# A change to a kernel

A Trainium2 kernel in Tile for eight cores. Each change is traced through the code before it is run; then its result is given, and at the end why.

## The inputs

From the reference program:

~~~python
kernel_name = 'mk_sandwich_d1_jaxref_r4_d1c13b'
_drawn_inputs = setup_float32
def setup_float32(seed: int=0):
    np.random.seed(seed)
    _w = jnp.asarray
    def _L0_attn_setup():
        import jax, jax.numpy as jnp
        import numpy as np
        EMBED_DIM = 512
        NUM_HEADS = 16
        HEAD_DIM = EMBED_DIM // NUM_HEADS
        WINDOW = 128
        THETA = 10000.0
        def _rope_cos_sin(seq_len, dim, dtype):
            inv_freq = 1.0 / THETA ** (jnp.arange(0, dim, 2, dtype=jnp.float32) / dim)
            t = jnp.arange(seq_len, dtype=jnp.float32)
            angles = t[:, None] * inv_freq[None, :]
            angles = jnp.repeat(angles, 2, axis=-1)
            return (jnp.cos(angles).astype(dtype), jnp.sin(angles).astype(dtype))
        def _rotate_half(x):
            x2 = x.reshape(*x.shape[:-1], x.shape[-1] // 2, 2)
            rot = jnp.stack([-x2[..., 1], x2[..., 0]], axis=-1)
            return rot.reshape(x.shape)
        key = jax.random.key(0)
        k1, k2, k3, k4 = jax.random.split(key, 4)
        x = jax.random.normal(k1, (2, 512, EMBED_DIM), dtype=jnp.float32)
        scale = 1.0 / np.sqrt(EMBED_DIM)
        W_qkv = jax.random.normal(k2, (EMBED_DIM, 3 * EMBED_DIM), dtype=jnp.float32) * scale
        W_out = jax.random.normal(k3, (EMBED_DIM, EMBED_DIM), dtype=jnp.float32) * scale
        b_out = jax.random.normal(k4, (EMBED_DIM,), dtype=jnp.float32) * 0.01
        return {'x': x, 'W_qkv': W_qkv, 'W_out': W_out, 'b_out': b_out}
    _L0_attn_in = _L0_attn_setup()
    def _L0_ffn_setup():
        import jax, jax.numpy as jnp
        import numpy as np
        D_MODEL = 512
        D_EXPERT = 2048
        EPS = 1e-08
        def ternary_quant(w):
            scale = jnp.mean(jnp.abs(w)) + EPS
            q = jnp.clip(jnp.round(w / scale), -1.0, 1.0) * scale
            return w + jax.lax.stop_gradient(q - w)
        key = jax.random.key(0)
        k_x, k_up, k_gate, k_down = jax.random.split(key, 4)
        std_in = 1.0 / np.sqrt(D_MODEL)
        std_exp = 1.0 / np.sqrt(D_EXPERT)
        return {'x': jax.random.normal(k_x, (4, 512, D_MODEL), dtype=jnp.float32), 'W_up': jax.random.normal(k_up, (D_EXPERT, D_MODEL), dtype=jnp.float32) * std_in, 'W_gate': jax.random.normal(k_gate, (D_EXPERT, D_MODEL), dtype=jnp.float32) * std_in, 'W_down': jax.random.normal(k_down, (D_MODEL, D_EXPERT), dtype=jnp.float32) * std_exp}
    _L0_ffn_in = _L0_ffn_setup()
    _d = {'L0_attn_x': _L0_attn_in['x'], 'L0_attn_W_qkv': _L0_attn_in['W_qkv'], 'L0_attn_W_out': _L0_attn_in['W_out'], 'L0_attn_b_out': _L0_attn_in['b_out'], 'L0_ffn_W_up': _L0_ffn_in['W_up'], 'L0_ffn_W_gate': _L0_ffn_in['W_gate'], 'L0_ffn_W_down': _L0_ffn_in['W_down']}
    _x0 = _d['L0_attn_x']
    _d['L0_attn_x'] = jax.random.normal(jax.random.fold_in(jax.random.key(0), 1), (2, 2048, 512), dtype=_x0.dtype)
    del _x0
    return _d
def setup_float32(seed=0):
    import zlib
    import numpy as np
    out = dict(_drawn_inputs(seed))
    spreads = {}
    factors = {}
    for name, (base, spread) in spreads.items():
        noise = np.random.default_rng([zlib.crc32(name.encode()), seed]).standard_normal(out[name].shape)
        drawn = base * np.exp(spread * noise) if base else spread * noise
        out[name] = jnp.asarray(drawn.astype(out[name].dtype))
    for name, factor in factors.items():
        out[name] = (out[name] * factor).astype(out[name].dtype)
    return out
def setup_inputs():
    return {k: jnp.asarray(v).astype(jnp.bfloat16) for k, v in setup_float32(0).items()}
~~~

## The kernel

This version passes the check below. Lines that stand in the diff are not repeated here, as marked.

~~~python
import numpy as np
# ... lines 2 to 14 stand in the diff
        "L0_ffn_W_up": (c, None),
        "L0_ffn_W_gate": (c, None),
        "L0_ffn_W_down": (None, c),
    }
def _tables():
    bf = ml_dtypes.bfloat16
    inv = 1.0 / 10000.0 ** (np.arange(0, 32, 2, dtype=np.float32) / 32)
    rc = np.zeros((8, 128, 1280), np.float32)
    dim = np.arange(128) % 32
    for p in range(8):
        pos = (p % 4) * 512 - 128 + np.arange(640)
        pos = np.maximum(pos, 0).astype(np.float32)
        ang = pos[None, :] * inv[dim // 2][:, None]
        rc[p, :, :640] = np.cos(ang)
        rc[p, :, 640:] = np.sin(ang)
    qi = np.arange(128)[:, None]
    kj = np.arange(128)[None, :]
    m = np.zeros((128, 256), np.float32)
    m[:, :128] = np.where(kj >= qi, 0, -1e30)
    m[:, 128:] = np.where(kj <= qi, 0, -1e30)
    mk = np.zeros((8, 128, 384), np.float32)
    for p in range(8):
        mk[p, :, :256] = m
        if p % 4 == 0:
            mk[p, :, :128] = -1e30
            mk[p, :, 256:] = -1e30
    ident = np.eye(128, dtype=np.float32)
    rot = np.zeros((128, 128), np.float32)
# ... lines 43 to 117 stand in the diff
        sall = P.tile([1, 8, 3], F32, name="sall")
        nc.vector.tensor_copy(out=smine[:], in_=pb[0:1, 0:3])
        with tc.collective(replica_groups=G8, shared_outs=[sall[:]], sems=1) as cc:
            (recv,) = cc.sems
# ... lines 122 to 128 stand in the diff
        rs1 = P.tile([128, 5], F32, name="rs1")
# ... lines 130 to 146 stand in the diff
        nc.vector.tensor_reduce(out=tot[:], in_=pb[:, 0:24].rearrange("p (r c) -> p c r", r=8), axis=AX, op=ALU.add)
        scl = P.tile([128, 3], F32, name="scl")
        nc.vector.tensor_scalar(out=scl[:], in0=tot[:], scalar1=1.0 / (2048 * 512), scalar2=1e-8, op0=ALU.mult, op1=ALU.add)
        hp = P.tile([128, 3], F32, name="hp")
# ... lines 151 to 217 stand in the diff
                                        (WUG[1][:].rearrange("p r a b c -> p r (a b c)"), stg_ug[:, 1].rearrange("p a b c -> p (a b c)")),
                                        (WD[:].rearrange("p r a b -> p r (a b)"), stg_d[:].rearrange("p a b -> p (a b)")))):
                cc.remote_dma_broadcast_einops(d, s, remote_sem=ss[i], repeat="R p f -> S p R f")
# ... lines 221 to 371 stand in the diff
~~~

## The check

Each version is built for the chip and then run in the instruction-level simulator with its race detector on. The run must end, and the outputs must be finite and agree with the reference within bounds. A version can fail by a data race, a semaphore race, a deadlock, NaN or inf, wrong values, a read of memory that it has not written, or a refusal by the build. The simulator fills memory that was never written with NaN and refuses most reads of bytes that still belong to an earlier tile. Tile gives a tile its slot at its first write; tiles of one tag take their slots in the order in which the code first writes them, while other ready work may be reordered; a deadlock over slots is found when the kernel is built.

## Change 1, to the kernel above

~~~diff
--- before.py
+++ after.py
@@ -2,13 +2,22 @@
 import ml_dtypes
 from contextlib import ExitStack
 from concourse import bass, mybir
+from concourse.libnrt import (
+    TRN2_NUM_CORES_PER_NODE,
+    PhysicalAddress,
+    get_dma_mask_from_physical,
+    logical_to_physical_core_id,
+)
+from concourse.kernels.custom_comms.operand import DstId, remote_transfer
 BF = mybir.dt.bfloat16
 F32 = mybir.dt.float32
+I32 = mybir.dt.int32
 ALU = mybir.AluOpType
 AF = mybir.ActivationFunctionType
 AX = mybir.AxisListType.X
 EPS = 1e-5
 SC = 1.0 / float(np.sqrt(32.0))
+SAFE = 60.0
 def input_shard_spec():
     c = ("core_a", "core_b", "hbm")
     return {
@@ -43,75 +52,86 @@
     for i in range(0, 128, 2):
         rot[i + 1, i] = -1.0
         rot[i, i + 1] = 1.0
-    cst = np.concatenate([ident, rot, m], axis=1)
+    hb = np.zeros((128, 32), np.float32)
+    for i in range(128):
+        hb[i, i // 32] = 1.0
+    cst = np.concatenate([ident, rot, m, hb], axis=1)
     return rc.astype(bf), mk.astype(bf), cst.astype(bf)
 def kernel(tc, ins, outs):
     nc = tc.nc
     x = ins["L0_attn_x"][:, :, :].rearrange("b s d -> (b s) d")
     out = outs[0][:, :, :].rearrange("b s d -> (b s) d")
     rc_np, mk_np, cst_np = _tables()
-    rc_d = nc.inline_tensor(rc_np, name="rope_tab_v1")
-    mk_d = nc.inline_tensor(mk_np, name="mask_tab_v1")
-    cst_d = nc.inline_tensor(cst_np, name="cst_tab_v1")
+    rc_d = nc.inline_tensor(rc_np, name="rope_tab")
+    mk_d = nc.inline_tensor(mk_np, name="mask_tab")
+    cst_d = nc.inline_tensor(cst_np, name="cst_tab")
     pid = nc.sync.partition_id()
     pida = nc.scalar.partition_id()
     G8 = [list(range(8))]
+    NODE = TRN2_NUM_CORES_PER_NODE
+    phys_of = [[logical_to_physical_core_id(lg, n, trn_type="TRN2") for lg in range(NODE)] for n in range(2)]
     with ExitStack() as st:
         P = st.enter_context(tc.sbuf_pool(name="per", bufs=1))
         W2 = st.enter_context(tc.sbuf_pool(name="w2", bufs=2))
-        W1 = st.enter_context(tc.sbuf_pool(name="w1", bufs=1))
-        W4 = st.enter_context(tc.sbuf_pool(name="w4", bufs=4))
-        PS = st.enter_context(tc.psum_pool(name="ps", bufs=4))
-        PSS = st.enter_context(tc.psum_pool(name="pss", bufs=1))
-        def bank(dt=F32, shape=(128, 512)):
-            return PS.tile(list(shape), dt, tag="b", name="b")
-        xt = P.tile([128, 5, 512], BF, name="xt")
-        halo = (pid * 512 + 3968) % 4096
-        nc.sync.dma_start(out=xt[:, 0, :], in_=x[bass.ds(halo, 128), :])
-        nc.sync.dma_start(
-            out=xt[:, 1:5, :],
-            in_=x[bass.ds(pid * 512, 512), :].rearrange("(n p) d -> p n d", p=128),
-        )
+        W3 = st.enter_context(tc.sbuf_pool(name="w3", bufs=3))
+        PM = st.enter_context(tc.psum_pool(name="pm", bufs=1))
         wu = P.tile([128, 2, 512], BF, name="wu")
         wg = P.tile([128, 2, 512], BF, name="wg")
         wd = P.tile([128, 4, 256], BF, name="wd")
         nc.scalar.dma_start(out=wu[:], in_=ins["L0_ffn_W_up"][:, :].rearrange("(n p) d -> p n d", p=128))
         nc.scalar.dma_start(out=wg[:], in_=ins["L0_ffn_W_gate"][:, :].rearrange("(n p) d -> p n d", p=128))
         nc.scalar.dma_start(out=wd[:], in_=ins["L0_ffn_W_down"][:, :].rearrange("(n p) d -> p n d", p=128))
-        cst = P.tile([128, 512], BF, name="cst")
+        xt = P.tile([128, 5, 512], BF, name="xt")
+        halo = (pid * 512 + 3968) % 4096
+        nc.sync.dma_start(
+            out=xt[:, 1:5, :],
+            in_=x[bass.ds(pid * 512, 512), :].rearrange("(n p) d -> p n d", p=128),
+        )
+        nc.sync.dma_start(out=xt[:, 0, :], in_=x[bass.ds(halo, 128), :])
+        cst = P.tile([128, 544], BF, name="cst")
         nc.sync.dma_start(out=cst[:], in_=cst_d[:, :])
-        ident, rotm, maskg = cst[:, 0:128], cst[:, 128:256], cst[:, 256:512]
-        wqkv = P.tile([128, 4, 1536], BF, name="wqkv")
-        nc.sync.dma_start(out=wqkv[:], in_=ins["L0_attn_W_qkv"][:, :].rearrange("(k p) f -> p k f", p=128))
+        ident, rotm, maskg, hbm = cst[:, 0:128], cst[:, 128:256], cst[:, 256:512], cst[:, 512:544]
+        wq_src = ins["L0_attn_W_qkv"][:, :].rearrange("(k p) f -> p k f", p=128)
+        wqkv = [P.tile([128, 4, 384], BF, name=f"wqkv{a}") for a in range(4)]
         rc = P.tile([128, 1280], BF, name="rc")
+        mk = P.tile([128, 384], BF, name="mk")
+        nc.sync.dma_start(out=wqkv[0][:], in_=wq_src[:, :, 0:384])
         nc.scalar.dma_start(out=rc[:], in_=rc_d[bass.ds(pida, 1), :, :].rearrange("o p f -> (o p) f"))
-        mk = P.tile([128, 384], BF, name="mk")
-        nc.scalar.dma_start(out=mk[:], in_=mk_d[bass.ds(pida, 1), :, :].rearrange("o p f -> (o p) f"))
+        for a in range(1, 4):
+            nc.sync.dma_start(out=wqkv[a][:], in_=wq_src[:, :, a * 384:(a + 1) * 384])
+        nc.sync.dma_start(out=mk[:], in_=mk_d[bass.ds(pid, 1), :, :].rearrange("o p f -> (o p) f"))
         wout = P.tile([128, 4, 512], BF, name="wout")
         nc.sync.dma_start(out=wout[:], in_=ins["L0_attn_W_out"][:, :].rearrange("(k p) f -> p k f", p=128))
         bout = P.tile([128, 512], BF, name="bout")
-        nc.gpsimd.memset(bout[:], 0.0)
-        nc.scalar.dma_start(out=bout[0:1, :], in_=ins["L0_attn_b_out"][:].rearrange("(o f) -> o f", o=1))
         ones = P.tile([128, 128], BF, name="ones")
-        nc.vector.memset(ones[:], 1.0)
         onesf = P.tile([128, 128], F32, name="onesf")
         nc.vector.memset(onesf[:], 1.0)
+        nc.vector.memset(ones[:], 1.0)
         negh = P.tile([128, 8], F32, name="negh")
         nc.vector.memset(negh[:], -0.5)
         zb = P.tile([128, 1], F32, name="zb")
         nc.vector.memset(zb[:], 0.0)
-        mpad = P.tile([128, 2, 4, 128], BF, name="mpad")
-        nc.gpsimd.memset(mpad[:], 0.0)
+        nc.gpsimd.memset(bout[:], 0.0)
+        nc.sync.dma_start(out=bout[0:1, :], in_=ins["L0_attn_b_out"][:].rearrange("(o f) -> o f", o=1))
+        mpad = P.tile([128, 4, 128], BF, name="mpad")
+        negmT = P.tile([128, 4, 4, 128], BF, name="negmT")
         va = P.tile([128, 5, 16, 33], BF, name="va")
-        nc.gpsimd.memset(va[:], 1.0)
+        nc.vector.memset(va[:, :, :, 32:33], 1.0)
+        nc.vector.memset(negmT[:], 0.0)
         sums = P.tile([128, 3], F32, name="sums")
-        junk = P.tile([128, 1024], BF, name="junk")
+        junk = W2.tile([128, 1024], BF, tag="ta", name="junk")
         nc.vector.tensor_reduce(out=sums[:, 0:1], in_=wu[:].rearrange("p a b -> p (a b)"), axis=AX, op=ALU.add,
                                 apply_absolute_value=True)
         nc.scalar.activation(out=junk[:], in_=wg[:].rearrange("p a b -> p (a b)"), func=AF.Abs, bias=zb[:],
                              accum_out=sums[:, 1:2])
-        nc.vector.tensor_reduce(out=sums[:, 2:3], in_=wd[:].rearrange("p a b -> p (a b)"), axis=AX, op=ALU.add,
-                                apply_absolute_value=True)
+        nc.scalar.activation(out=junk[:], in_=wd[:].rearrange("p a b -> p (a b)"), func=AF.Abs, bias=zb[:],
+                             accum_out=sums[:, 2:3])
+        pst = ExitStack()
+        PS = pst.enter_context(tc.psum_pool(name="ps", bufs=7))
+        def bank(dt=F32, shape=(128, 512)):
+            return PS.tile(list(shape), dt, tag="b", name="b")
+        def mbank(dt=F32, shape=(128, 512)):
+            return PM.tile(list(shape), dt, tag="m", name="m")
         pb = bank()
         nc.tensor.matmul(pb[0:1, 0:3], lhsT=onesf[:, 0:1], rhs=sums[:], start=True, stop=True)
         smine = P.tile([1, 3], F32, name="smine")
@@ -122,7 +142,7 @@
             n = cc.remote_dma_broadcast_einops(sall[:], smine[:], remote_sem=recv, repeat="R p f -> S p R f")
             cc.wait_inc(recv, n or 16, acquire=[sall[:]])
         def stats(src, mv):
-            bs = W4.tile([128, 6], F32, tag="bs", name="bs")
+            bs = W3.tile([128, 6], F32, tag="bs", name="bs")
             nc.vector.bn_stats(out=bs[:], in_=src)
             nc.vector.bn_aggr(out=mv, in_=bs[:])
         mv1 = P.tile([128, 5, 2], F32, name="mv1")
@@ -130,17 +150,18 @@
         xn = P.tile([128, 5, 512], BF, name="xn")
         xnT = P.tile([128, 4, 640], BF, name="xnT")
         ve = P.tile([128, 5], F32, name="ve")
-        for t in range(5):
+        for t in (1, 2, 3, 4, 0):
             stats(xt[:, t, :], mv1[:, t, :])
         nc.vector.tensor_scalar(out=ve[:], in0=mv1[:, :, 1], scalar1=EPS, scalar2=None, op0=ALU.add)
         nc.gpsimd.tensor_tensor(out=rs1[:], in0=ve[:], in1=negh[:, 0:5], op=ALU.pow)
-        for t in range(5):
+        for t in (1, 2, 3, 4, 0):
             nc.vector.tensor_scalar(out=xn[:, t, :], in0=xt[:, t, :], scalar1=mv1[:, t, 0:1], scalar2=rs1[:, t:t + 1],
                                     op0=ALU.subtract, op1=ALU.mult)
             pt = bank(BF)
             for k in range(4):
                 nc.tensor.transpose(pt[:, k * 128:(k + 1) * 128], xn[:, t, k * 128:(k + 1) * 128], ident)
-            nc.vector.tensor_copy(out=xnT[:, :, t * 128:(t + 1) * 128], in_=pt[:].rearrange("p (k c) -> p k c", k=4))
+            nc.scalar.activation(out=xnT[:, :, t * 128:(t + 1) * 128], in_=pt[:].rearrange("p (k c) -> p k c", k=4),
+                                 func=AF.Copy)
         pb = bank()
         nc.tensor.matmul(pb[:, 0:24], lhsT=onesf[0:1, :], rhs=sall[:].rearrange("o r c -> o (r c)"), start=True, stop=True)
         tot = P.tile([128, 3], F32, name="tot")
@@ -151,67 +172,31 @@
         nc.vector.tensor_scalar(out=hp[:], in0=scl[:], scalar1=0.5, scalar2=None, op0=ALU.mult)
         hn = P.tile([128, 3], F32, name="hn")
         nc.vector.tensor_scalar(out=hn[:], in0=scl[:], scalar1=-0.5, scalar2=None, op0=ALU.mult)
+        stg_ug = P.tile([128, 2, 2, 4, 128], BF, name="stg_ug")
+        stg_d = P.tile([128, 2, 512], BF, name="stg_d")
+        for i, wt in enumerate((wu, wg, wd)):
+            A = W2.tile([128, 1024], BF, tag="ta", name="ta")
+            B = W2.tile([128, 1024], BF, tag="tb", name="tb")
+            src = wt[:].rearrange("p a b -> p (a b)")
+            nc.vector.tensor_scalar(out=A[:], in0=src, scalar1=hp[:, i:i + 1], scalar2=None, op0=ALU.is_gt)
+            nc.vector.tensor_scalar(out=B[:], in0=src, scalar1=hn[:, i:i + 1], scalar2=-1.0, op0=ALU.is_ge, op1=ALU.add)
+            for eh in range(2):
+                pb = bank()
+                for k in range(4):
+                    c0 = (eh * 512 + k * 128) if i < 2 else (k * 256 + eh * 128)
+                    for j, M in enumerate((A, B)):
+                        nc.tensor.matmul(pb[:, k * 128:(k + 1) * 128], lhsT=M[:, c0:c0 + 128], rhs=ident,
+                                         start=(j == 0), stop=(j == 1))
+                dst = stg_ug[:, eh, i, :, :].rearrange("p k c -> p (k c)") if i < 2 else stg_d[:, eh, :]
+                nc.scalar.activation(out=dst, in_=pb[:], func=AF.Copy)
         e2 = P.tile([128, 1], F32, name="e2")
         nc.vector.tensor_scalar(out=e2[:], in0=scl[:, 1:2], scalar1=scl[:, 2:3], scalar2=2.0, op0=ALU.mult, op1=ALU.mult)
         nc.vector.reciprocal(out=e2[:], in_=e2[:])
         nc.vector.tensor_scalar(out=e2[:], in0=e2[:], scalar1=scl[:, 0:1], scalar2=None, op0=ALU.mult)
         eps2 = P.tile([128, 1], F32, name="eps2")
         nc.vector.tensor_scalar(out=eps2[:], in0=e2[:], scalar1=e2[:], scalar2=EPS, op0=ALU.mult, op1=ALU.mult)
-        stg_ug = P.tile([128, 2, 2, 4, 128], BF, name="stg_ug")
-        stg_d = P.tile([128, 2, 512], BF, name="stg_d")
-        AB = []
-        for i, wt in enumerate((wu, wg, wd)):
-            A = P.tile([128, 1024], BF, name=f"ta{i}")
-            B = P.tile([128, 1024], BF, name=f"tb{i}")
-            src = wt[:].rearrange("p a b -> p (a b)")
-            nc.vector.tensor_scalar(out=A[:], in0=src, scalar1=hp[:, i:i + 1], scalar2=None, op0=ALU.is_gt)
-            nc.vector.tensor_scalar(out=B[:], in0=src, scalar1=hn[:, i:i + 1], scalar2=-1.0, op0=ALU.is_ge, op1=ALU.add)
-            AB.append((A, B))
-        for eh in range(2):
-            for i in range(2):
-                pb = bank()
-                for k in range(4):
-                    c0 = eh * 512 + k * 128
-                    for j in range(2):
-                        nc.tensor.matmul(pb[:, k * 128:(k + 1) * 128], lhsT=AB[i][j][:, c0:c0 + 128], rhs=ident,
-                                         start=(j == 0), stop=(j == 1))
-                nc.scalar.activation(out=stg_ug[:, eh, i, :, :].rearrange("p k c -> p (k c)"), in_=pb[:], func=AF.Copy)
-        for et in range(2):
-            pb = bank()
-            for dt_ in range(4):
-                c0 = dt_ * 256 + et * 128
-                for j in range(2):
-                    nc.tensor.matmul(pb[:, dt_ * 128:(dt_ + 1) * 128], lhsT=AB[2][j][:, c0:c0 + 128], rhs=ident,
-                                     start=(j == 0), stop=(j == 1))
-            nc.scalar.activation(out=stg_d[:, et, :], in_=pb[:], func=AF.Copy)
         WUG = [P.tile([128, 8, 2, 4, 128], BF, name=f"WUG{h}") for h in range(2)]
         WD = P.tile([128, 8, 2, 512], BF, name="WD")
-        KT = P.tile([128, 4, 640], BF, name="KT")
-        QT = P.tile([128, 4, 512], BF, name="QT")
-        def proj_rope(dst, a, c, t0, n, dcol):
-            pb = bank()
-            for k in range(4):
-                lw = wqkv[:, k, a * 384:(a + 1) * 384].rearrange("p (f c) -> p f c", c=3)[:, :, c]
-                nc.tensor.matmul(pb[:, 0:n], lhsT=lw, rhs=xnT[:, k, t0:t0 + n], start=(k == 0), stop=(k == 3))
-            qb = W4.tile([128, 512], BF, tag="qb", name="qb")
-            nc.scalar.activation(out=qb[:, 0:n], in_=pb[:, 0:n], func=AF.Copy)
-            pr = bank()
-            nc.tensor.matmul(pr[:, 0:n], lhsT=rotm, rhs=qb[:, 0:n], start=True, stop=True)
-            rs = W4.tile([128, 512], BF, tag="rs", name="rs")
-            nc.vector.tensor_tensor(out=rs[:, 0:n], in0=pr[:, 0:n], in1=rc[:, 640 + t0:640 + t0 + n], op=ALU.mult)
-            qc = W4.tile([128, 512], BF, tag="qc", name="qc")
-            nc.vector.tensor_tensor(out=qc[:, 0:n], in0=qb[:, 0:n], in1=rc[:, t0:t0 + n], op=ALU.mult)
-            nc.vector.tensor_tensor(out=dst[:, a, dcol:dcol + n], in0=qc[:, 0:n], in1=rs[:, 0:n], op=ALU.add)
-        for a in range(4):
-            proj_rope(KT, a, 1, 0, 128, 0)
-            proj_rope(KT, a, 1, 128, 512, 128)
-            proj_rope(QT, a, 0, 128, 512, 0)
-        for t in range(5):
-            pb = bank()
-            for k in range(4):
-                rv = wqkv[:, k, :].rearrange("p (f c) -> p f c", c=3)[:, :, 2]
-                nc.tensor.matmul(pb[:], lhsT=xnT[:, k, t * 128:(t + 1) * 128], rhs=rv, start=(k == 0), stop=(k == 3))
-            nc.scalar.activation(out=va[:, t, :, 0:32], in_=pb[:].rearrange("p (h d) -> p h d", d=32), func=AF.Copy)
         with tc.collective(replica_groups=G8, shared_outs=[WUG[0][:], WUG[1][:], WD[:]], sems=3) as cc:
             ss = cc.sems
             for i, (d, s) in enumerate(((WUG[0][:].rearrange("p r a b c -> p r (a b c)"), stg_ug[:, 0].rearrange("p a b c -> p (a b c)")),
@@ -221,151 +206,209 @@
             cc.wait_inc(ss[0], 16, acquire=[WUG[0][:]])
             cc.wait_inc(ss[1], 16, acquire=[WUG[1][:]])
             cc.wait_inc(ss[2], 16, acquire=[WD[:]])
-        x1 = P.tile([128, 4, 512], F32, name="x1")
+        KT = P.tile([128, 4, 640], BF, name="KT")
+        QT = P.tile([128, 4, 512], BF, name="QT")
+        def proj_rope(dst, a, c, t0, n, dcol):
+            pb = bank()
+            for k in range(4):
+                lw = wqkv[a][:, k, :].rearrange("p (f c) -> p f c", c=3)[:, :, c]
+                nc.tensor.matmul(pb[:, 0:n], lhsT=lw, rhs=xnT[:, k, t0:t0 + n], start=(k == 0), stop=(k == 3))
+            qb = W3.tile([128, 512], BF, tag="qb", name="qb")
+            nc.scalar.activation(out=qb[:, 0:n], in_=pb[:, 0:n], func=AF.Copy)
+            pr = bank()
+            nc.tensor.matmul(pr[:, 0:n], lhsT=rotm, rhs=qb[:, 0:n], start=True, stop=True)
+            rs = W3.tile([128, 512], BF, tag="rs", name="rs")
+            nc.vector.tensor_tensor(out=rs[:, 0:n], in0=pr[:, 0:n], in1=rc[:, 640 + t0:640 + t0 + n], op=ALU.mult)
+            qc = W3.tile([128, 512], BF, tag="qc", name="qc")
+            nc.vector.tensor_tensor(out=qc[:, 0:n], in0=qb[:, 0:n], in1=rc[:, t0:t0 + n], op=ALU.mult)
+            nc.vector.tensor_tensor(out=dst[:, a, dcol:dcol + n], in0=qc[:, 0:n], in1=rs[:, 0:n], op=ALU.add)
+        for a in range(4):
+            proj_rope(KT, a, 1, 128, 512, 128)
+            proj_rope(QT, a, 0, 128, 512, 0)
+            proj_rope(KT, a, 1, 0, 128, 0)
+        nmx = P.tile([128, 4], F32, name="nmx")
+        for i, (src, t0, n) in enumerate(((QT, 0, 512), (KT, 128, 512), (KT, 0, 128))):
+            pb = bank()
+            for a in range(4):
+                sq = W2.tile([128, 512], BF, tag="sq", name="sq")
+                nc.vector.tensor_tensor(out=sq[:, 0:n], in0=src[:, a, t0:t0 + n], in1=src[:, a, t0:t0 + n], op=ALU.mult)
+                nc.tensor.matmul(pb[32 * a:32 * a + 32, 0:n], lhsT=hbm, rhs=sq[:, 0:n], start=True, stop=True,
+                                 tile_position=(0, 32 * a))
+            nc.vector.tensor_reduce(out=nmx[:, i:i + 1], in_=pb[:, 0:n], axis=AX, op=ALU.max)
+        nc.vector.tensor_tensor(out=nmx[:, 3:4], in0=nmx[:, 1:2], in1=nmx[:, 2:3], op=ALU.max)
+        viol = P.tile([128, 1], F32, name="viol")
+        nc.vector.tensor_scalar(out=viol[:], in0=nmx[:, 3:4], scalar1=nmx[:, 0:1], scalar2=(SAFE / SC) ** 2,
+                                op0=ALU.mult, op1=ALU.is_gt)
+        pf = bank()
+        nc.tensor.matmul(pf[0:1, 0:1], lhsT=onesf[:, 0:1], rhs=viol[:], start=True, stop=True)
+        flag = P.tile([1, 1], I32, name="flag")
+        nc.vector.tensor_copy(out=flag[:], in_=pf[0:1, 0:1])
+        for t in range(5):
+            pb = bank()
+            for a in range(4):
+                for k in range(4):
+                    rv = wqkv[a][:, k, :].rearrange("p (f c) -> p f c", c=3)[:, :, 2]
+                    nc.tensor.matmul(pb[:, a * 128:(a + 1) * 128], lhsT=xnT[:, k, t * 128:(t + 1) * 128], rhs=rv,
+                                     start=(k == 0), stop=(k == 3))
+            nc.scalar.activation(out=va[:, t, :, 0:32], in_=pb[:].rearrange("p (h d) -> p h d", d=32), func=AF.Copy)
+        pst.close()
+        SS = st.enter_context(tc.psum_pool(name="pss", bufs=1))
+        PF = st.enter_context(tc.psum_pool(name="pf", bufs=2))
+        S = SS.tile([128, 4, 2, 256], F32, name="S")
+        def true_max():
+            nc.vector.memset(mpad[:], 0.0)
+            for b in range(4):
+                mask = mk[:, 0:256] if b == 0 else maskg
+                for a in range(4):
+                    for hh in range(4):
+                        sl = slice(32 * hh, 32 * hh + 32)
+                        nc.tensor.matmul(S[:, hh, a % 2, :], lhsT=QT[sl, a, b * 128:(b + 1) * 128],
+                                         rhs=KT[sl, a, b * 128:b * 128 + 256], start=True, stop=True,
+                                         tile_position=(32 * hh, 0))
+                    sm = W2.tile([128, 4, 256], F32, tag="sm", name="sm", bufs=1)
+                    nc.vector.tensor_tensor(out=sm[:], in0=S[:, :, a % 2, :],
+                                            in1=mask.rearrange("p (o k) -> p o k", o=1).to_broadcast([128, 4, 256]), op=ALU.add)
+                    nc.vector.tensor_reduce(out=mpad[:, a, :].rearrange("p (h z) -> p h z", z=32)[:, :, 0], in_=sm[:],
+                                            axis=AX, op=ALU.max)
+                pt = mbank(BF)
+                for a in range(4):
+                    nc.tensor.transpose(pt[:, a * 128:(a + 1) * 128], mpad[:, a, :], ident)
+                nc.scalar.activation(out=negmT[:, b].rearrange("p a q -> p (a q)"), in_=pt[:], func=AF.Copy, scale=-1.0)
+        rv = nc.values_load(flag[0:1, 0:1], min_val=0, max_val=128,
+                            engines=[mybir.EngineType.PE, mybir.EngineType.DVE, mybir.EngineType.Activation])
+        with tc.If(rv > 0):
+            true_max()
+        x1 = P.tile([128, 4, 512], BF, name="x1")
         xn2T = P.tile([128, 4, 4, 128], BF, name="xn2T")
         hsu = hp[:, 0:1]
+        def rstd(mv, eps, extra=None):
+            v = W3.tile([128, 1], F32, tag="v", name="v")
+            nc.vector.tensor_scalar(out=v[:], in0=mv[:, 1:2], scalar1=eps, scalar2=None, op0=ALU.add)
+            r = W3.tile([128, 1], F32, tag="r", name="r")
+            nc.gpsimd.tensor_tensor(out=r[:], in0=v[:], in1=negh[:, 0:1], op=ALU.pow)
+            return r
+        def ln_psum(zp, eps):
+            mv = W3.tile([128, 2], F32, tag="mv", name="mv")
+            stats(zp[:], mv[:])
+            r = rstd(mv, eps)
+            nb = W3.tile([128, 1], F32, tag="nb", name="nb")
+            nc.vector.tensor_scalar(out=nb[:], in0=mv[:, 0:1], scalar1=r[:], scalar2=-1.0, op0=ALU.mult, op1=ALU.mult)
+            t = W2.tile([128, 512], BF, tag="t", name="t")
+            nc.scalar.activation(out=t[:], in_=zp[:], func=AF.Identity, scale=r[:], bias=nb[:])
+            return t
         def lnz(zp, b):
-            mv = W4.tile([128, 2], F32, tag="mv", name="mv")
-            stats(zp[:], mv[:])
-            v = W4.tile([128, 1], F32, tag="v", name="v")
-            nc.vector.tensor_scalar(out=v[:], in0=mv[:, 1:2], scalar1=EPS, scalar2=None, op0=ALU.add)
-            r = W4.tile([128, 1], F32, tag="r", name="r")
-            nc.gpsimd.tensor_tensor(out=r[:], in0=v[:], in1=negh[:, 0:1], op=ALU.pow)
-            t = W4.tile([128, 512], F32, tag="t", name="t")
-            nc.vector.tensor_scalar(out=t[:], in0=zp[:], scalar1=mv[:, 0:1], scalar2=r[:], op0=ALU.subtract, op1=ALU.mult)
+            t = ln_psum(zp, EPS)
             nc.vector.tensor_tensor(out=x1[:, b, :], in0=t[:], in1=xt[:, b + 1, :], op=ALU.add)
-            mv = W4.tile([128, 2], F32, tag="mv", name="mv")
+            mv = W3.tile([128, 2], F32, tag="mv", name="mv")
             stats(x1[:, b, :], mv[:])
-            v = W4.tile([128, 1], F32, tag="v", name="v")
-            nc.vector.tensor_scalar(out=v[:], in0=mv[:, 1:2], scalar1=EPS, scalar2=None, op0=ALU.add)
-            r = W4.tile([128, 1], F32, tag="r", name="r")
-            nc.gpsimd.tensor_tensor(out=r[:], in0=v[:], in1=negh[:, 0:1], op=ALU.pow)
-            r2 = W4.tile([128, 1], F32, tag="r2", name="r2")
+            r = rstd(mv, EPS)
+            r2 = W3.tile([128, 1], F32, tag="r2", name="r2")
             nc.vector.tensor_scalar(out=r2[:], in0=r[:], scalar1=hsu, scalar2=None, op0=ALU.mult)
             xn2 = W2.tile([128, 512], BF, tag="xn2", name="xn2")
             nc.vector.tensor_scalar(out=xn2[:], in0=x1[:, b, :], scalar1=mv[:, 0:1], scalar2=r2[:], op0=ALU.subtract, op1=ALU.mult)
-            pt = bank(BF)
+            pt = mbank(BF)
             for k in range(4):
                 nc.tensor.transpose(pt[:, k * 128:(k + 1) * 128], xn2[:, k * 128:(k + 1) * 128], ident)
-            nc.vector.tensor_copy(out=xn2T[:, b, :, :], in_=pt[:].rearrange("p (k c) -> p k c", k=4))
+            nc.scalar.activation(out=xn2T[:, b, :, :], in_=pt[:].rearrange("p (k c) -> p k c", k=4), func=AF.Copy)
         def attn(b):
-            negmT = W2.tile([128, 4, 128], BF, tag="negmT", name="negmT")
-            mp = mpad[:, b % 2]
-            for u in range(2):
-                S = PSS.tile([128, 4, 2, 256], F32, tag="S", name="S")
-                for al in range(2):
-                    a = 2 * u + al
-                    for hh in range(4):
-                        nc.tensor.matmul(S[:, hh, al, :], lhsT=QT[32 * hh:32 * hh + 32, a, b * 128:(b + 1) * 128],
-                                         rhs=KT[32 * hh:32 * hh + 32, a, b * 128:b * 128 + 256],
-                                         start=(al == 0), stop=(al == 1), tile_position=(32 * hh, 0))
-                mask = mk[:, 0:256] if b == 0 else maskg
-                for hh in range(4):
-                    sm = W4.tile([128, 2, 256], F32, tag="sm", name="sm")
-                    nc.vector.tensor_tensor(out=sm[:], in0=S[:, hh, :, :],
-                                            in1=mask.rearrange("p (o k) -> p o k", o=1).to_broadcast([128, 2, 256]), op=ALU.add)
-                    nc.vector.tensor_reduce(out=mp[:, 2 * u:2 * u + 2, 32 * hh], in_=sm[:], axis=AX, op=ALU.max)
-            pt = bank(BF)
-            for a in range(4):
-                nc.tensor.transpose(pt[:, a * 128:(a + 1) * 128], mp[:, a, :], ident)
-            nc.scalar.activation(out=negmT[:].rearrange("p a q -> p (a q)"), in_=pt[:], func=AF.Copy, scale=-1.0)
             o = W2.tile([128, 16, 32], BF, tag="o", name="o")
             for u in range(2):
-                S = PSS.tile([128, 4, 2, 256], F32, tag="S", name="S")
-                for hh in range(4):
-                    sl = slice(32 * hh, 32 * hh + 1)
-                    rhs = negmT[sl, 2 * u:2 * u + 2, :]
-                    for half in range(2):
-                        nc.tensor.matmul(S[:, hh, :, half * 128:half * 128 + 128], lhsT=ones[sl, :], rhs=rhs,
-                                         start=(half == 0), stop=False, tile_position=(32 * hh, 0), skip_group_check=True)
+                PTs = []
+                for a in (2 * u, 2 * u + 1):
+                    Sa = S[:, :, a % 2, :]
+                    for hh in range(4):
+                        sl = slice(32 * hh, 32 * hh + 1)
+                        nc.tensor.matmul(Sa[:, hh, :].rearrange("p (f q) -> p f q", f=2), lhsT=ones[sl, :],
+                                         rhs=negmT[sl, b, a, :].rearrange("p (o q) -> p o q", o=1).to_broadcast([1, 2, 128]),
+                                         start=True, stop=False, tile_position=(32 * hh, 0), skip_group_check=True)
                     if b == 0:
-                        nc.tensor.matmul(S[:, hh, :, 0:128], lhsT=ones[sl, :],
-                                         rhs=mk[sl, 256:384].rearrange("p (o k) -> p o k", o=1).to_broadcast([1, 2, 128]),
-                                         start=False, stop=False, tile_position=(32 * hh, 0), skip_group_check=True)
-                for al in range(2):
-                    a = 2 * u + al
+                        for hh in range(4):
+                            sl = slice(32 * hh, 32 * hh + 1)
+                            nc.tensor.matmul(Sa[:, hh, 0:128], lhsT=ones[sl, :], rhs=mk[sl, 256:384],
+                                             start=False, stop=False, tile_position=(32 * hh, 0), skip_group_check=True)
                     for half in range(2):
                         for hh in range(4):
                             sl = slice(32 * hh, 32 * hh + 32)
                             k0 = b * 128 + half * 128
-                            nc.tensor.matmul(S[:, hh, al, half * 128:half * 128 + 128],
+                            nc.tensor.matmul(Sa[:, hh, half * 128:half * 128 + 128],
                                              lhsT=KT[sl, a, k0:k0 + 128], rhs=QT[sl, a, b * 128:(b + 1) * 128],
-                                             start=False, stop=(al == 1 and half == 1), tile_position=(32 * hh, 0),
+                                             start=False, stop=(half == 1), tile_position=(32 * hh, 0),
                                              skip_group_check=True)
-                PT = W2.tile([128, 2, 8, 128], BF, tag="PT", name="PT")
-                nc.scalar.activation(out=PT[:].rearrange("p f h q -> p h f q"),
-                                     in_=S[:].rearrange("p h a (f q) -> p (h a) f q", f=2), func=AF.Exp, scale=SC)
-                nc.gpsimd.affine_select(out=PT[:, 0], in_=PT[:, 0], pattern=[[0, 8], [-1, 128]], compare_op=ALU.is_ge,
-                                        fill=0.0, base=0, channel_multiplier=1)
-                nc.gpsimd.affine_select(out=PT[:, 1], in_=PT[:, 1], pattern=[[0, 8], [1, 128]], compare_op=ALU.is_ge,
-                                        fill=0.0, base=0, channel_multiplier=-1)
-                av = bank(F32, (128, 8, 33))
-                for hh in range(4):
-                    for al in range(2):
-                        i = hh * 2 + al
+                    PT = W3.tile([128, 2, 4, 128], BF, tag="PT", name="PT")
+                    nc.scalar.activation(out=PT[:].rearrange("p f h q -> p h f q"),
+                                         in_=Sa.rearrange("p h (f q) -> p h f q", f=2), func=AF.Exp, scale=SC)
+                    nc.gpsimd.affine_select(out=PT[:, 0], in_=PT[:, 0], pattern=[[0, 4], [-1, 128]], compare_op=ALU.is_ge,
+                                            fill=0.0, base=0, channel_multiplier=1)
+                    nc.gpsimd.affine_select(out=PT[:, 1], in_=PT[:, 1], pattern=[[0, 4], [1, 128]], compare_op=ALU.is_ge,
+                                            fill=0.0, base=0, channel_multiplier=-1)
+                    PTs.append(PT)
+                av = mbank(F32, (128, 8, 33))
+                for al in range(2):
+                    for hh in range(4):
                         h = (2 * u + al) * 4 + hh
                         for half in range(2):
-                            nc.tensor.matmul(av[:, al * 4 + hh, :], lhsT=PT[:, half, i, :], rhs=va[:, b + half, h, :],
+                            nc.tensor.matmul(av[:, al * 4 + hh, :], lhsT=PTs[al][:, half, hh, :], rhs=va[:, b + half, h, :],
                                              start=(half == 0), stop=(half == 1))
                 rcp = W2.tile([128, 8], F32, tag="rcp", name="rcp")
                 nc.vector.reciprocal(out=rcp[:], in_=av[:, :, 32])
                 nc.vector.tensor_tensor(out=o[:, 8 * u:8 * u + 8, :], in0=av[:, :, 0:32],
                                         in1=rcp[:].rearrange("p (h o) -> p h o", o=1).to_broadcast([128, 8, 32]), op=ALU.mult)
             of = o[:].rearrange("p h d -> p (h d)")
-            pt = bank(BF)
+            pt = mbank(BF)
             for k in range(4):
                 nc.tensor.transpose(pt[:, k * 128:(k + 1) * 128], of[:, k * 128:(k + 1) * 128], ident)
             oT = W2.tile([128, 4, 128], BF, tag="oT", name="oT")
             nc.scalar.activation(out=oT[:].rearrange("p k c -> p (k c)"), in_=pt[:], func=AF.Copy)
-            zp = bank()
+            zp = mbank()
             for k in range(4):
                 nc.tensor.matmul(zp[:], lhsT=oT[:, k, :], rhs=wout[:, k, :], start=(k == 0), stop=False)
             nc.tensor.matmul(zp[:], lhsT=ones[:], rhs=bout[:], start=False, stop=True)
             lnz(zp, b)
         def ffn(b):
-            y = bank()
+            y = PF.tile([128, 512], F32, tag="y", name="y", bufs=1)
             for eh in range(2):
                 for rp in range(4):
-                    f = bank(F32, (128, 2, 2, 128))
+                    f = PF.tile([128, 2, 2, 128], F32, tag="f", name="f")
                     for rr in range(2):
                         r = rp * 2 + rr
                         for i in range(2):
                             for k in range(4):
                                 nc.tensor.matmul(f[:, rr, i, :], lhsT=WUG[eh][:, r, i, k, :], rhs=xn2T[:, b, k, :],
                                                  start=(k == 0), stop=(k == 3))
-                    th = W4.tile([128, 2, 128], BF, tag="th", name="th")
+                    th = W3.tile([128, 2, 128], BF, tag="th", name="th")
                     nc.scalar.activation(out=th[:], in_=f[:, :, 0, :], func=AF.Tanh)
-                    p = W4.tile([128, 2, 128], BF, tag="p", name="p")
+                    p = W3.tile([128, 2, 128], BF, tag="p", name="p")
                     nc.vector.scalar_tensor_tensor(out=p[:], in0=th[:], scalar=1.0, in1=f[:, :, 0, :], op0=ALU.add, op1=ALU.mult)
-                    h = W4.tile([128, 2, 128], BF, tag="h", name="h")
+                    h = W3.tile([128, 2, 128], BF, tag="h", name="h")
                     nc.vector.tensor_tensor(out=h[:], in0=p[:], in1=f[:, :, 1, :], op=ALU.mult)
                     for rr in range(2):
                         r = rp * 2 + rr
                         first = eh == 0 and rp == 0 and rr == 0
                         last = eh == 1 and rp == 3 and rr == 1
                         nc.tensor.matmul(y[:], lhsT=h[:, rr, :], rhs=WD[:, r, eh, :], start=first, stop=last)
-            mv = W4.tile([128, 2], F32, tag="mv", name="mv")
-            stats(y[:], mv[:])
-            v = W4.tile([128, 1], F32, tag="v", name="v")
-            nc.vector.tensor_scalar(out=v[:], in0=mv[:, 1:2], scalar1=eps2[:], scalar2=None, op0=ALU.add)
-            r = W4.tile([128, 1], F32, tag="r", name="r")
-            nc.gpsimd.tensor_tensor(out=r[:], in0=v[:], in1=negh[:, 0:1], op=ALU.pow)
-            t = W4.tile([128, 512], F32, tag="t", name="t")
-            nc.vector.tensor_scalar(out=t[:], in0=y[:], scalar1=mv[:, 0:1], scalar2=r[:], op0=ALU.subtract, op1=ALU.mult)
+            t = ln_psum(y, eps2[:])
             fin = P.tile([128, 512], BF, name=f"fin{b}")
             nc.vector.tensor_tensor(out=fin[:], in0=t[:], in1=x1[:, b, :], op=ALU.add)
             return fin
-        fins = []
-        for b in range(4):
-            attn(b)
-            if b > 0:
-                fins.append(ffn(b - 1))
-        fins.append(ffn(3))
-        rcv = [None] * 4
-        for b in range(4):
-            rcv[b] = W1.tile([128, 8, 512], BF, tag="rcv", name="rcv")
-            with tc.collective(replica_groups=G8, shared_outs=[rcv[b][:]], sems=1) as cc:
-                (rs_,) = cc.sems
-                cc.remote_dma_broadcast_einops(rcv[b][:], fins[b][:], remote_sem=rs_, repeat="R p f -> S p R f")
-                cc.wait_inc(rs_, 16, acquire=[rcv[b][:]])
-            nc.sync.dma_start(out=out.rearrange("(r n p) d -> n p r d", r=8, p=128)[b], in_=rcv[b][:])
+        rcv = [P.tile([128, 8, 512], BF, name=f"rcv{b}") for b in range(4)]
+        with tc.collective(replica_groups=G8, shared_outs=[r[:] for r in rcv], sems=4) as cc:
+            def send(b, fin):
+                for arm in tc.SwitchCoreId([mybir.EngineType.Pool], n=2 * NODE):
+                    rank = arm.logical % 8
+                    ps = arm.pa.phys
+                    pd = phys_of[arm.node_id_4 & 1][arm.logical % NODE - rank]
+                    pa = PhysicalAddress.from_phys(pd)
+                    cc.remote_dma_fused([remote_transfer(
+                        dst_ids=[DstId(rid=pa.rid, pnc=pa.pnc)],
+                        dma_engine_mask=get_dma_mask_from_physical(ps, pd),
+                        remote_sem=cc.sems[b].sem, src=fin[:], dst=rcv[b][:, rank, :])])
+                    if rank == 0:
+                        cc.wait_inc(cc.sems[b], 96, acquire=[rcv[b][:]])
+                nc.sync.dma_start(out=out.rearrange("(r n p) d -> n p r d", r=8, p=128)[b], in_=rcv[b][:])
+            attn(0)
+            attn(1)
+            for b in range(4):
+                fin = ffn(b)
+                send(b, fin)
+                if b < 2:
+                    attn(b + 2)
~~~

### Trace

1. Hunks in order.
 - Imports, `I32`, `SAFE`, and a head-selector `hb` that makes `cst` 544 columns wide.
 - Pools: `W1`/`W4` give way to `W3` (3 slots). PSUM becomes `PM` (1), then `PS` (7, closed midway), then `SS` and `PF`.
 - Loads: `wqkv` becomes four tiles; `mk` and `bout` move queue; `negmT` is persistent; `junk` joins tag `ta`.
 - Layer norm order is (1,2,3,4,0) with ACT evacuation. The ternary tiles rotate in `ta`/`tb`, and the weight collective moves ahead of the projections.
 - New: `nmx`, `viol`, `flag`, and a `tc.If` around `true_max`.
 - Attention works per `a` on one persistent `S`; `x1` becomes BF.
 - The output broadcast becomes `remote_dma_fused` into four `rcv` tiles, with a wait of 96 on rank 0.

2. PSUM space. First phase: `PM` 1 + `PS` 7 = 8 banks. After `pst.close()`, `S` `[128, 4, 2, 256]` F32 is 8192 bytes, 4 banks. `f` is 2048 bytes twice, `y` one bank, `PM` one: 4 + 2 + 1 + 1 = 8. It fits exactly.

3. SBUF in bytes per partition, small tiles padded to 32.
 - `P` through `wout`: 6144 + 5120 + 1088 + 12288 + 2560 + 768 + 4096 = 32064.
 - Through `va`: bout 1024, ones 768, negh/zb 64, mpad 1024, negmT 4096, va 5280, giving 44320. Small statistics plus `xn` and `xnT` reach 54976.
 - Staging 6144 and e2/eps2 64 give 61184; WUG and WD 49152 give 110336; KT/QT 9216 and small 96 give 119648.
 - x1, xn2T, four fins 12288, rcv 32768: 164704.
 - `W2`: ta, tb 8192, sq 2048, sm 4096 (`bufs=1`), xn2, t, o, oT 8192, rcp 64 = 22592.
 - `W3`: qb/rs/qc 9216, PT 6144, th/p/h 4608, small 576 = 20544.
 - Total 207840. The Trainium skill's SBUF page gives about 208 KiB usable, 212992. About 5 KiB remains.

4. Does `junk` in tag `ta` stall? It is first written by ACT, written again by ACT, and never read. A for i=0 takes slot 2, i=1 takes junk's slot, i=2 takes the first A's slot after its matmuls. Every release is by earlier work, so no cycle forms.

5. Ternary staging. For i=2, eh=1, k=3, c0 = 3·256+128 = 896, ending at 1024. For i=1, eh=1, k=3, c0 = 512+384 = 896. The two-matmul groups run one after another, each closed before the next start, so clearing bits in the bank loses nothing. The destinations match those of the removed loops.

6. Are all bytes of `va` written? The memset gives column 32 of every (t, h); the V copies give 0:32 for t=0..4. `wqkv[a]` with c=2 yields 128 features from a·128, which are heads 4a to 4a+3. Complete.

7. Norm bound. `hb[i, i // 32]` has 32 columns, of which 0..3 are nonzero. Output partitions 32a..32a+32 with `tile_position=(0, 32 * a)` cover all 128 rows for a=0..3, so `nmx` reads no unwritten row. Column tiles may share a bank. The threshold is (60·5.657)² ≈ 115200. Q and K entries are near unit variance, so squared norms are about 32 with maxima under about 100; a product near 10⁴ leaves `viol` zero. The branch is not taken. Exponents then stay below 60, exp(60) ≈ 1e26, finite in bf16 and fp32.

8. Branch and its tiles. `rv` is loaded on PE, DVE and Activation, exactly the engines `true_max` uses. If skipped, is `negmT` defined? `nc.vector.memset(negmT[:], 0.0)` closes that. `mpad` is touched only inside. `S` is not read after a skipped branch before attention writes it with `start=True`.

9. `S` accumulation. Bank hh holds both a%2 halves. For a=0 the ones matmul writes 256 columns with `start=True`, clearing the whole bank's bits; the mask (b=0) and two K·Q matmuls add. For a=1 the start clears half 0's bits again, but that group is finished and its data stays. Could a=1's start overtake a=0's additions? Tile serializes PE against the exp of a=0 in the same bank, and TensorE pairs keep queue order. The four row tiles go to four different banks, so the row-tile collision on the PSUM page is avoided.

10. Attention tiles. PT for a=0,1,2 take three slots; a=3 waits for the u=0 `av` matmuls, coded earlier. `mbank` order is av, av, pt, zp, pt: each is consumed before the next first write. In `lnz`, `zp` is last read by the Identity activation, before xn2's transposes. No loop of waits. For b=0 the halo row `mk[sl, 256:384]` adds -1e30 on cores with p%4==0 only, so those exponentials become 0.

11. `ln_psum`: nb = mean·r·(-1), then r·z + nb, equal to the removed subtract-multiply. `eps2[:]` goes to `scalar1` as a pointer. BF `x1` costs about 2⁻⁹ relative, mild for a bf16 output.

12. Output exchange. Each core sends `fin` to logical core minus rank, the rank-0 core, at `rcv[b][:, rank, :]`. Eight ranks fill eight disjoint rows, each with its own tile and semaphore per b. Is 96 the full count? If a sender adds one per engine of its mask, 4·16 + 4·8 = 96 would fit four cores on the same die and four on the other. The mask function is not printed, so this is consistent rather than proved. Does rank 0's Pool wait block a peer? Peers wait for no data from rank 0 in this exchange, so no cycle arises.

13. What do ranks 1 to 7 store? `nc.sync.dma_start(out=..., in_=rcv[b][:])` runs on every core, while remote writes reach only rank 0. Those seven cores copy bytes nobody wrote into their own `out`, which would be NaN there. Whether this fails depends on which core's output is compared; the printed lines do not say. The rank-0 copy holds all 8·4·128 = 4096 rows, and its wait acquires `rcv[b]` before the store.

14. Weighing. Space, banks, accumulation and arithmetic close. Two places rest on things not printed: the count of 96, and the unwritten `rcv` on seven cores, which would show first as NaN in an output. The fact that rank 0 alone is singled out, with a count that decomposes by die, fits an output taken from rank 0. The riskiest new access is the read of `rcv[b]`, closed on rank 0 by `cc.wait_inc(cc.sems[b], 96, acquire=[rcv[b][:]])`. The forecast is a pass, with E as the main alternative.

Verdict before the run: it passes the check (chance of passing: 64 in 100).

### Result

The version read memory that it had not written, or went out of bounds.

~~~text
concourse.bass_interp.WorkerFailure: Worker process crashed during simulation: 2 (exit code 1), 5 (exit code 1)
Worker 2 raised RuntimeError: Attempt to read data for sbuf tensor rcv0_797 (id: 128) accessed memory that's uninitialized
(The other workers' errors are in this exception's `raised`, and on stderr.)
~~~

## Trying a fix

Step 13 found this fault: worker 2 reads `rcv0_797`, the tile `rcv[0]`, uninitialized; the message also lists worker 5. Only rank 0 receives and declares 96, yet every core stores. The store must run on rank 0 alone, keeping the gather and its queue.

~~~diff
--- before.py
+++ after.py
@@ -405,5 +405,6 @@
                     if rank == 0:
                         cc.wait_inc(cc.sems[b], 96, acquire=[rcv[b][:]])
-                nc.sync.dma_start(out=out.rearrange("(r n p) d -> n p r d", r=8, p=128)[b], in_=rcv[b][:])
+                with tc.If(pid < 1):
+                    nc.sync.dma_start(out=out.rearrange("(r n p) d -> n p r d", r=8, p=128)[b], in_=rcv[b][:])
             attn(0)
             attn(1)
~~~

The branch on `pid` skips the read of `rcv[b]` on the seven cores that receive nothing. On core 0 the store stays after the join and so waits for 96. Three risks remain: the check may want the output on every core, the count 96 rests on an unprinted mask, and the branch must accept a value held on the sync engine alone. A core output left unwritten is the heaviest of them. Chance of passing: 60 in 100.

The patched version passed the check.

The run confirms that skipping the store where `pid` is not 0 cures the fault, and that the check does not need `out` written on the other seven cores; the patched version was not run on a chip. The gather and the sync queue stay; what goes is those cores' copy of `out`, and each store now stands in a branch. The forecast's "the count 96 rests on an unprinted mask" remains: the pass fits 96 and does not derive it.

## Why change 1 failed

A core may read its own copy of a receive buffer only if that core or a peer has written that copy. In the kernel before the change, `remote_dma_broadcast_einops` gave every core all eight rows, which is why the same store on all cores was sound.

`cc.wait_inc` under `if rank == 0:` does not protect the others: a dependent after the join waits for the largest count over the arms, and the join pads the other arms up to it. Their store is thus released with no data behind it. On a chip the unguarded store would copy stale SBUF bytes into those cores' `out`.

The trace in hindsight. Step 13 found the fault: "Those seven cores copy bytes nobody wrote into their own `out`". It then made failure depend on "which core's output is compared". The check as stated fails a read of memory the version has not written, whatever becomes of the copy. The DMA's read of `rcv[b]` is itself the refusal, so no NaN need reach an output, and step 14's "would show first as NaN in an output" was false as well. Step 14 let a guess about the output core outweigh a finding that does not depend on the schedule.

Step 12 treated `cc.wait_inc` as a wait that could block Pool. By default it executes nothing and holds back this core's uses of the acquired buffer.

Step 3's total, 207840 bytes, recounts from its parts, 164704 + 22592 + 20544.

To carry over. When a broadcast to all cores becomes a send to one core, check every later reader of the receive buffer that still runs on all cores. A DMA whose source was never written fails this check on the read, whether or not its copy is ever compared.
